# Layer-norm shift, engine assignment and early-event order reworked in the start-up phase, with smaller changes to constants and one gated-FFN sum

A Trainium2 kernel in Tile, reviewed for correctness before it was run.

## The reference

~~~python
import numpy as np
import jax
import jax.numpy as jnp
def _softmax(x, axis=-1):
    return jax.nn.softmax(x, axis=axis)
def _gelu(x):
    return jax.nn.gelu(x, approximate=True)
def _silu(x):
    return jax.nn.silu(x)
def _sigmoid(x):
    return jax.nn.sigmoid(x)
def _layernorm(x, axis=-1, eps=1e-05):
    m = jnp.mean(x, axis=axis, keepdims=True)
    v = jnp.var(x, axis=axis, keepdims=True)
    return (x - m) / jnp.sqrt(v + eps)
def _scatter_add(tgt, idx, src, axis=0):
    return tgt.at[idx].add(src)
def _segment_sum(src, seg, n):
    return jax.ops.segment_sum(src, seg, n)
kernel_name = 'mk_recurrent_d1_jaxref_r8_570c44'
def setup_inputs(seed: int=0):
    np.random.seed(seed)
    _w = jnp.asarray
    def _L0_attn_setup():
        import jax, jax.numpy as jnp
        import numpy as np
        BLOCK_H = 32
        BLOCK_W = 32
        N_FEAT = 512
        K_FEAT = 512
        key = jax.random.key(seed)
        k1, k2, k3 = jax.random.split(key, 3)
        data = jax.random.normal(k1, (4, 128, K_FEAT), dtype=jnp.float32)
        weight = jax.random.normal(k2, (N_FEAT, K_FEAT), dtype=jnp.float32) * 0.02
        nb, kb = (N_FEAT // BLOCK_H, K_FEAT // BLOCK_W)
        block_pattern = jax.random.randint(k3, (nb, kb), 0, 2, dtype=jnp.int32)
        mask = jnp.repeat(jnp.repeat(block_pattern, BLOCK_H, axis=0), BLOCK_W, axis=1)
        return {'data': data, 'weight': weight, 'mask': mask}
    _L0_attn_in = _L0_attn_setup()
    def _L0_ffn_setup():
        import jax, jax.numpy as jnp
        import numpy as np
        RMS_EPS = 1e-05
        key = jax.random.key(seed)
        k1, k2, k3, k4 = jax.random.split(key, 4)
        B, S, H, I = (1, 256, 512, 1792)
        x = jax.random.normal(k1, (B, S, H), dtype=jnp.float32)
        ln_w = jnp.ones((H,), dtype=jnp.float32)
        gate_w = jax.random.normal(k2, (I, H), dtype=jnp.float32) * 0.02
        up_w = jax.random.normal(k3, (I, H), dtype=jnp.float32) * 0.02
        down_w = jax.random.normal(k4, (H, I), dtype=jnp.float32) * 0.02
        return {'x': x, 'ln_w': ln_w, 'gate_w': gate_w, 'up_w': up_w, 'down_w': down_w}
    _L0_ffn_in = _L0_ffn_setup()
    _d = {'L0_attn_data': _L0_attn_in['data'], 'L0_attn_weight': _L0_attn_in['weight'], 'L0_attn_mask': _L0_attn_in['mask'], 'L0_ffn_ln_w': _L0_ffn_in['ln_w'], 'L0_ffn_gate_w': _L0_ffn_in['gate_w'], 'L0_ffn_up_w': _L0_ffn_in['up_w'], 'L0_ffn_down_w': _L0_ffn_in['down_w']}
    _x0 = _d['L0_attn_data']
    _d['L0_attn_data'] = jax.random.normal(jax.random.fold_in(jax.random.key(seed), 1), (2, 1024, 512), dtype=_x0.dtype)
    del _x0
    return _d
def reference(L0_attn_data, L0_attn_weight, L0_attn_mask, L0_ffn_ln_w, L0_ffn_gate_w, L0_ffn_up_w, L0_ffn_down_w):
    def _L0_attn_ref(data, weight, mask):
        import jax, jax.numpy as jnp
        import numpy as np
        BLOCK_H = 32
        BLOCK_W = 32
        N_FEAT = 512
        K_FEAT = 512
        N, K = weight.shape
        nb, kb = (N // BLOCK_H, K // BLOCK_W)
        block_mask = mask.reshape(nb, BLOCK_H, kb, BLOCK_W).astype(jnp.float32).sum(axis=(1, 3)) > 0
        elem_mask = jnp.repeat(jnp.repeat(block_mask, BLOCK_H, axis=0), BLOCK_W, axis=1)
        w_masked = weight * elem_mask.astype(weight.dtype)
        out = jnp.einsum('bsk,nk->bsn', data, w_masked)
        return out
    def _L0_ffn_ref(x, ln_w, gate_w, up_w, down_w):
        import jax, jax.numpy as jnp
        import numpy as np
        RMS_EPS = 1e-05
        var = jnp.mean(jnp.square(x), axis=-1, keepdims=True)
        nx = x * jax.lax.rsqrt(var + RMS_EPS) * ln_w
        g = jnp.einsum('bsh,ih->bsi', nx, gate_w)
        u = jnp.einsum('bsh,ih->bsi', nx, up_w)
        return jnp.einsum('bsi,hi->bsh', jax.nn.silu(g) * u, down_w)
    x = L0_attn_data
    xn = _layernorm(x, axis=-1)
    s = _L0_attn_ref(xn, L0_attn_weight, L0_attn_mask)
    g = _silu(_L0_ffn_ref(xn, L0_ffn_ln_w, L0_ffn_gate_w, L0_ffn_up_w, L0_ffn_down_w))
    x = x + s * g
    return x
~~~

## The kernel before

This version passed the check below.

~~~python
from contextlib import ExitStack
import concourse.bass as bass
import concourse.tile as tile
from concourse import mybir
from concourse.masks import make_identity
from concourse._compat import with_exitstack
F32 = mybir.dt.float32
I32 = mybir.dt.int32
AF = mybir.ActivationFunctionType
ALU = mybir.AluOpType
AX = mybir.AxisListType
P = 128
W = 512
BLK = 32
EPS = 1e-5
OUTER = (1, 2, 6, 5, 7, 3, 4)
@with_exitstack
def tile_masked_linear_gated_ffn(
    ctx: ExitStack,
    tc: tile.TileContext,
    x: bass.AP,
    x_t: bass.AP,
    ln_w: bass.AP,
    gu: bass.AP,
    wm: bass.AP,
    mask: bass.AP,
    down: bass.AP,
    out_t: bass.AP,
):
    nc = tc.nc
    NT, H = x.shape
    KC = H // P
    G = gu.shape[0]
    NTT = NT // W
    TT = W // P
    assert KC == 4 and NTT == 4
    h_dram = tc.dram_tile([7, G, 2, P, W], F32, name="h_dram")
    s_dram = tc.dram_tile([KC, NTT, P, W], F32, name="s_dram")
    rms_dram = tc.dram_tile([NT], F32, name="rms_dram")
    fac_dram = tc.dram_tile([2, 2, W], F32, name="fac_dram")
    acc_dram = tc.dram_tile([G + 1, P, 4, W], F32, name="acc_dram")
    dw_dram = tc.dram_tile([4, P, G, 256], F32, name="dw_dram")
    const = ctx.enter_context(tc.tile_pool(name="const", bufs=1))
    small = ctx.enter_context(tc.tile_pool(name="small", bufs=2))
    big = ctx.enter_context(tc.tile_pool(name="big", bufs=1))
    ps = ctx.enter_context(tc.tile_pool(name="ps", bufs=1, space=bass.MemoryType.PSUM))
    HD = {1: 0, 2: 1, 3: 2, 5: 3, 6: 4, 7: 5, 4: 6}
    events = []
    EARLY = {}
    def at(pos, fn, *args):
        events.append((pos, len(events), fn, args))
    RINGS = (("B1", 7), ("B2", 7), ("B6", 7), ("B5", 7), ("B7", 7), ("B3", 7), ("B4", 7),
             ("acc", 8), ("v5", 9), ("vc", 4), ("s5", 2), ("s2", 2),
             ("a1", 6), ("free", 3), ("q", 5), ("s", 4), ("c1", 4), ("tmp", 6))
    mem = big.tile([P, sum(n for _, n in RINGS), W], F32, tag="mem", name="mem")
    ring, first_slot = {}, {}
    for tag, n in RINGS:
        first_slot[tag] = sum(m for _, m in ring.values())
        ring[tag] = [0, n]
    F = first_slot
    def slot(tag, name=None):
        i, n = ring[tag]
        ring[tag][0] += 1
        return mem[:, first_slot[tag] + i % n, :]
    def slots(i, n):
        return mem[:, i : i + n, :]
    PSB = {"X": 3, "Y": 2, "Z": 1, "V": 2}
    def bank(tag, name):
        return ps.tile([P, W], F32, tag=tag, name=name, bufs=PSB[tag])
    def add(eng, o, a, b, op=ALU.add):
        eng.tensor_tensor(o, a, b, op)
    dve, pool, act = nc.vector, nc.gpsimd, nc.scalar
    lnw_sb = const.tile([P, KC], F32, tag="lnw", name="lnw_sb")
    eps2 = const.tile([P, 1], F32, tag="eps2", name="eps2")
    stat_0 = const.tile([P, 1], F32, tag="stat_0", name="stat_0")
    zero = const.tile([P, 1], F32, tag="zero", name="zero")
    ident = const.tile([P, P], F32, tag="ident", name="ident")
    blockones = const.tile([P, P], F32, tag="blockones", name="blockones")
    keep = const.tile([P, 4, 16], F32, tag="keep", name="keep")
    def constants():
        nc.gpsimd.memset(eps2, EPS * EPS)
        nc.vector.memset(zero, 0.0)
        make_identity(nc, ident)
        nc.scalar.activation(stat_0, eps2, AF.Sqrt)
        nc.vector.memset(blockones, 0.0)
        for b in range(P // BLK):
            nc.gpsimd.memset(blockones[b * BLK : (b + 1) * BLK, b * BLK : (b + 1) * BLK], 1.0)
    xt, raw, stat = {}, {}, {}
    agg = small.tile([P, NTT, TT, 2], F32, tag="agg", name="agg", bufs=1)
    fac = small.tile([P, 2, 2, TT], F32, tag="fac", name="fac", bufs=1)
    rms = small.tile([P, NTT, TT], F32, tag="rms", name="rms", bufs=1)
    def load_x(t):
        for i in range(TT):
            xt[t, i] = mem[:, first_slot[("B6", "vc", "v5", "B4")[t]] + i, :]
            nc.sync.dma_start(xt[t, i], x[(t * TT + i) * P : (t * TT + i + 1) * P, :])
    def stats(t, i):
        st = small.tile([P, 6], F32, tag="st", name=f"st_{t}_{i}")
        nc.vector.bn_stats(st, xt[t, i])
        nc.vector.bn_aggr(agg[:, t, i, :], st)
    shift = small.tile([P, 1], F32, tag="shift", name="shift", bufs=1)
    def stats_act(t, i):
        v, junk, s = xt[t, i], mem[:, F["q"], :], W ** -0.5
        nc.scalar.activation(junk, v, AF.Identity, scale=-s / W, accum_out=shift)
        nc.scalar.activation(junk, v, AF.Square, bias=shift, scale=s, accum_out=agg[:, t, i, 1:2])
        nc.scalar.mul(agg[:, t, i, 0:1], shift, -1.0 / s)
    def factors(t, i=0, n=TT):
        if t < 2:
            scl = small.tile([P, n], F32, tag="scl", name=f"scl_{t}_{i}", bufs=3)
            nb = small.tile([P, n], F32, tag="nb", name=f"nb_{t}_{i}", bufs=3)
        else:
            scl, nb = fac[:, t - 2, 0, :], fac[:, t - 2, 1, :]
        for k in range(n):
            stat[t, i + k] = (scl[:, k : k + 1], nb[:, k : k + 1])
        rows = slice(i, i + n)
        def last():
            nc.vector.reciprocal(scl, scl)
            nc.vector.scalar_tensor_tensor(nb, agg[:, t, rows, 0], -1.0, scl, ALU.mult, ALU.mult)
        return [lambda: nc.scalar.activation(scl, agg[:, t, rows, 1], AF.Sqrt, bias=eps2, scale=1.0 + EPS), last]
    def normalise(t, i, eng, cols=slice(0, W)):
        scl, nb = stat[t, i]
        v = xt[t, i][:, cols]
        if eng is not act:
            eng.tensor_scalar(v, v, scl, nb, ALU.mult, ALU.add)
            return
        nc.scalar.activation(v, v, AF.Identity, bias=nb, scale=scl)
    pt = {}
    def transpose(t, c, i, tag):
        if (t, c) not in pt:
            pt[t, c] = bank(tag, f"pt_{t}_{c}")
        nc.tensor.transpose(pt[t, c][:, i * P : (i + 1) * P], xt[t, i][:, c * P : (c + 1) * P], ident)
    def evacuate(t, c, eng):
        K, k, Hh, n = c // 2, c % 2, t // 2, t % 2
        tag = {(0, 0): "B1", (1, 0): "B2", (1, 1): "B3"}[K, Hh]
        r = slot("tmp" if (k, n) == (0, 1) else tag, f"raw_{c}_{t}")
        if eng is act:
            nc.scalar.copy(r, pt[t, c])
        else:
            nc.vector.tensor_copy(r, pt[t, c])
        raw[c, t] = r
    def rms_factor():
        def first():
            nc.vector.tensor_scalar_add(rms, agg[:, :, :, 1], EPS)
            nc.vector.reciprocal(rms, rms)
            nc.vector.tensor_mul(rms, agg[:, :, :, 1], rms)
            nc.vector.tensor_scalar_add(rms, rms, EPS)
        return [first, lambda: nc.scalar.activation(rms, rms, AF.Sqrt)]
    def rms_store():
        b = bank("V", "rms_rows")
        nc.tensor.transpose(b[: NTT * TT, :P], rms.rearrange("p t i -> p (t i)"), ident)
        rows = small.tile([NTT * TT, P], F32, tag="rows", name="rms_rows")
        nc.vector.tensor_copy(rows, b[: NTT * TT, :P])
        nc.sync.dma_start(rms_dram.rearrange("(i p) -> i p", p=P), rows)
    rms_bc = {}
    def rms_rows(t):
        rms_bc[t] = mem[:, F["a1"] + t, :]
        nc.sync.dma_start(rms_bc[t], rms_dram[t * W : (t + 1) * W].unsqueeze(0).to_broadcast([P, W]))
    u12, fac_bc = {}, {}
    def load_xt(t, c):
        K, k, n = c // 2, c % 2, t % 2
        v = mem[:, F["v5"] + 4 + 2 * n + k, :] if K == 0 else slot("tmp" if (k, n) == (0, 1) else "B3")
        (u12 if K == 0 else raw)[(k, n) if K == 0 else (c, t)] = v
        nc.sync.dma_start(v, x_t[c, t])
    def fac_rows(t):
        b = bank("V", f"fac_rows_{t}")
        nc.tensor.transpose(b[: 2 * TT, :P], fac[:, t - 2].rearrange("p f i -> p (f i)"), ident)
        rows = small.tile([2 * TT, P], F32, tag="rows", name=f"fac_sb_{t}")
        nc.scalar.copy(rows, b[: 2 * TT, :P])
        nc.sync.dma_start(fac_dram[t - 2].rearrange("f (i p) -> (f i) p", p=P), rows)
        for f in range(2):
            fac_bc[t, f] = mem[:, F["B6"] + 3 + 2 * (t - 2) + f, :]
            nc.sync.dma_start(fac_bc[t, f], fac_dram[t - 2, f].unsqueeze(0).to_broadcast([P, W]))
    def scale_xt(t, c, f):
        v = u12[c, t % 2] if c < 2 else raw[c, t]
        add(pool, v, v, fac_bc[t, f], (ALU.mult, ALU.add)[f])
    bblk, bop = {}, {}
    def outer_b(q, k, n, eng):
        B = lambda K, H_: raw[2 * K + k, 2 * H_ + n]
        if q in (1, 2, 3):
            bblk[q, k, n] = B(*{1: (0, 0), 2: (1, 0), 3: (1, 1)}[q])
            return
        o = mem[:, F["free"], :] if (q, k, n) == (4, 0, 1) else slot("tmp" if (k, n) == (0, 1) else f"B{q}")
        a, b, op = {
            7: lambda: (B(1, 1), u12[k, n], ALU.subtract),
            6: lambda: (bblk[7, k, n], B(0, 0), ALU.add),
            5: lambda: (B(1, 1), bblk[6, k, n], ALU.subtract),
            4: lambda: (B(1, 0), bblk[6, k, n], ALU.subtract),
        }[q]()
        if (q, k, n) in held:
            a, b = {7: (a, held[q, k, n]), 6: (a, held[q, k, n]), 5: (held[q, k, n], b)}[q]
        add(eng, o, a, b, op)
        bblk[q, k, n] = o
    held = {}
    def hold(key, v):
        held[key] = bank("V", "held_" + "_".join(map(str, key)))
        nc.scalar.copy(held[key], v())
    def outer_b_held(pos, lag, q, k, n):
        v = {7: lambda: u12[k, n], 6: lambda: raw[k, n], 5: lambda: raw[2 + k, 2 + n]}[q]
        at(pos - lag, hold, (q, k, n), v)
        at(pos, outer_b, q, k, n, dve)
    def inner_b_held(pos, lag, q, m):
        at(pos - lag, hold, (q, m), lambda: bblk[q, *{5: (0, 1), 6: (1, 1)}[m]])
        at(pos, inner_b, q, m, dve)
    def inner_b(q, m, eng):
        b11, b12, b21, b22 = (bblk.get((q, k, n)) for k in (0, 1) for n in (0, 1))
        if q in (1, 2):
            b11, b21, b22 = (raw.get((2 * (q - 1) + k, n)) for k, n in ((0, 0), (1, 0), (1, 1)))
        o = slot(f"B{q}", f"t{q}_{m}")
        if q in (1, 2):
            b12 = pt[1, 2 * (q - 1)]
            if m == 6:
                b22 = pt[1, 2 * (q - 1) + 1]
        a, b = {
            5: lambda: (b12, b11),
            6: lambda: (b22, bop[q, 5]),
            7: lambda: (b22, b12),
            4: lambda: (b21, bop[q, 6]),
        }[m]()
        add(eng, o, held.get((q, m), a), b, ALU.subtract)
        bop[q, m] = o
    def operand(q, m):
        if m in (1, 2, 3):
            k, n = {1: (0, 0), 2: (1, 0), 3: (1, 1)}[m]
            if q in (1, 2, 3):
                K, Hh = {1: (0, 0), 2: (1, 0), 3: (1, 1)}[q]
                return raw[2 * K + k, 2 * Hh + n]
            return bblk[q, k, n]
        return bop[q, m]
    BLOCKS = (6, 5, 7, 3, 4)
    aq, aop, wblk = {}, {}, {}
    def w_slots(g):
        return (F["s"], F["s"] + 5) if g % 2 else (F["q"], F["a1"] + 4)
    def load_a(g, K):
        aq[g, 0, K] = mem[:, F["a1"] + 2 * (g % 3) + K, :]
        nc.sync.dma_start(aq[g, 0, K], gu[g, 0, K] if g < G else wm[0, K])
    def scaled(o, a, g, K, eng=act, cs=(0, 1)):
        if g == G:
            if o is not a:
                nc.scalar.copy(o, a)
            return
        for c in cs:
            cols, w = slice(c * 256, (c + 1) * 256), lnw_sb[:, 2 * K + c : 2 * K + c + 1]
            if eng is pool:
                nc.gpsimd.tensor_scalar(o[:, cols], a[:, cols], w, zero, ALU.mult, ALU.add)
            else:
                nc.scalar.mul(o[:, cols], a[:, cols], w)
    def scale_a(g, K, eng=act, cs=(0, 1)):
        scaled(aq[g, 0, K], aq[g, 0, K], g, K, eng, cs)
    BLOCK = ((1, (1, 0)), (4, (1, 1)), (0, (0, 0)), (3, (0, 1)))
    def load_block(g, part=BLOCK):
        i, _ = w_slots(g)
        wblk[g] = [mem[:, i + k, :] for k in range(5)]
        for k, (R, K) in part:
            nc.sync.dma_start(wblk[g][k], gu[g, R, K] if g < G else wm[R, K])
    def outer_a(g):
        b = wblk[g]
        v = {}
        def in_bank(k, K):
            v[k] = bank("V", f"a{k}_{g}")
            scaled(v[k], b[k], g, K)
        return [lambda: scaled(b[2], b[1], g, 0), lambda: scaled(b[4], b[4], g, 1), lambda: in_bank(1, 0),
                lambda: in_bank(0, 0), lambda: add(dve, b[1], v[1], b[4]),
                lambda: add(dve, b[2], v[0], b[2], ALU.subtract), lambda: add(dve, b[0], b[1], v[0], ALU.subtract),
                lambda: in_bank(3, 1), lambda: add(dve, b[3], v[3], b[0], ALU.subtract)]
    mrows = {}
    def load_mask(R, K):
        mrows[R, K] = mem[:, F["q"] + 2 * R + K, :].bitcast(I32)
        nc.sync.dma_start(mrows[R, K], mask[R, K])
    mask_sums = small.tile([P, 4, 16], F32, tag="mask_sums", name="mask_sums", bufs=1)
    def mask_rows(R, K):
        nc.vector.tensor_reduce(mask_sums[:, 2 * R + K, :], mrows[R, K].rearrange("p (b j) -> p b j", j=BLK), AX.X, ALU.add)
    def mask_blocks():
        pm = bank("V", "pm")
        nc.tensor.matmul(pm[:, :64], blockones, mask_sums.rearrange("p a b -> p (a b)"), start=True, stop=True)
        nc.vector.tensor_scalar(keep.rearrange("p a b -> p (a b)"), pm[:, :64], 0.0, None, ALU.is_gt)
    def mask_a(v, R, K, eng=pool):
        v = v.rearrange("p (b j) -> p b j", j=BLK)
        k = keep[:, 2 * R + K, :].unsqueeze(2).to_broadcast([P, 16, BLK])
        eng.tensor_tensor(v, v, k, ALU.mult)
    def inner_a(g, part, k0=0, n=2):
        if part == 1:
            i, si, qs = F["a1"] + 2 * (g % 3), F["s"] + 2 * (g % 2), (1, 2)
        else:
            i, si, qs = *w_slots(g), BLOCKS
        a, s = slots(i + k0, n), slots(si + k0, n)
        a11, a21, a12, a22 = (a[:, :, k * P : (k + 1) * P] for k in range(4))
        s1, s2, s3, s4 = (s[:, :, k * P : (k + 1) * P] for k in range(4))
        for k in range(n):
            aop[g, qs[k0 + k]] = {1: a11[:, k], 2: a12[:, k], 3: s4[:, k], 4: a22[:, k],
                                  5: s1[:, k], 6: s2[:, k], 7: s3[:, k]}
        return [lambda: add(pool, s1, a21, a22), lambda: add(pool, s2, s1, a11, ALU.subtract),
                lambda: add(pool, s4, a12, s2, ALU.subtract), lambda: add(pool, s3, a11, a21, ALU.subtract)]
    def weights(g, q, m):
        if q < 3 and m in (1, 2, 4):
            return aq[g, 0, q - 1][:, {1: 0, 2: 2, 4: 3}[m] * P :][:, :P]
        return aop[g, q][m]
    def instance(j, g, q, prior, dest, after):
        st = {}
        seeded = j > 1
        def mm(m, tag, key, first):
            if first and key not in st:
                st[key] = bank("Y" if key == "z" and j == 1 else tag, f"{key}_{j}")
            nc.tensor.matmul(st[key], weights(g, q, m), operand(q, m), start=first and not (key == "z" and seeded),
                             stop=True, skip_group_check=True)
        def seed():
            if seeded:
                st["z"] = bank("Z", f"z_{j}")
                nc.scalar.copy(st["z"], st["x"])
            else:
                st["s1"] = slot("s2" if j else "s5", f"s1_{j}")
                if prior is None:
                    nc.scalar.copy(st["s1"], st["x"])
                else:
                    add(dve, st["s1"], st["x"], prior(0))
        def snap(key, name, i):
            s = st[name] = slot(name, f"{name}_{j}")
            if prior is None:
                nc.scalar.copy(s, st[key])
            else:
                add(dve, s, st[key], prior(i))
        def total(key, name, i):
            if key == "z" and not seeded:
                name = "s1"
            if name:
                add(dve, dest(i), st[key], st[name])
            elif prior is None:
                nc.scalar.copy(dest(i), st[key])
            else:
                add(dve, dest(i), st[key], prior(i))
        at(EARLY.get((j, 0), 7 * j + 1), seed)
        for off, m, tag, first, snapshot, out in (
            (0, 1, "X", True, None, None),
            (2, 5, "Y", True, ("s5", 3), None),
            (3, 2, "Z", True, None, (None, 0)),
            (4, 6, "X", False, ("s2", 1), None),
            (6, 3, "Y", False, None, ("s2", 1)),
            (8, 7, "X", False, None, ("s5", 3)),
            (12, 4, "X", False, None, (None, 2)),
        ):
            key, pos = tag.lower(), 7 * j + off
            at(EARLY.get((j, m), pos), mm, m, tag, key, first)
            if snapshot:
                at(pos + 1, snap, key, *snapshot)
            elif out:
                pos += 2.3 if prior is None and m == 2 and seeded else 1
                if m == 2:
                    pos = EARLY.get((j, "z"), pos)
                at(pos, total, key, *out)
                after(out[1], pos)
    def group(g, where):
        def tiles(i):
            return lambda k: mem[:, i + k, :]
        acc, v5, c1 = tiles(F["acc"] + 4 * (g % 2)), tiles(F["v5"] + 4 * (g % 2)), tiles(F["c1"] if g % 2 else F["vc"])
        vc = tiles(F["tmp"] + 2 if g % 2 else F["vc"])
        h11 = tiles(F["a1"])
        gate = {}
        def silu(key, t):
            gate[key] = bank("V", f"gate_{g}_{key[2]}")
            nc.scalar.activation(gate[key], t(), AF.Silu)
        hs, hpos = {}, {}
        def h_out(key, a, b, n):
            nc.vector.tensor_mul(a(), gate[key], b())
            hs[key] = a()
            q = {(0, 0): 1, (1, 0): 2, (1, 1): 3}.get(key[:2])
            if q:
                nc.sync.dma_start(h_dram[HD[q], g, n], a())
        def done(R, Hh, tiles):
            ready = {}
            def after(i, pos):
                r, n = divmod(i, 2)
                if g == G:
                    at(pos + 1, lambda: nc.sync.dma_start(s_dram[2 * R + r, 2 * Hh + n], tiles(i)))
                    return
                ready[i] = pos
                if n in ready and n + 2 in ready:
                    key = (R, Hh, n)
                    p = max(ready[n] + 1.2, ready[n + 2] - 0.5, SILU)
                    at(p, silu, key, lambda: tiles(n))
                    hpos[key] = max(p, ready[n + 2]) + (3.9 if key == (1, 1, 0) else 1.3)
                    at(hpos[key], h_out, key, lambda: tiles(n), lambda: tiles(n + 2), n)
            return after
        def summed(dst, src, into, then=None, engines=(pool,) * 4):
            def after(i, pos):
                at(pos + 1.2, lambda: add(engines[i], into(i), dst(i), src(i)))
                if then:
                    then(i, pos + 3.2)
            return after
        nothing = lambda i, pos: None
        setup = {
            1: (None, acc, nothing),
            2: (acc, c1, done(0, 0, c1)),
            6: (acc, acc, nothing),
            5: (None, v5, summed(v5, acc, vc)),
            7: (acc, acc, summed(v5, acc, v5, done(1, 1, v5), (dve, dve, pool, pool) if g < G else (pool,) * 4)),
            3: (vc, vc, done(0, 1, vc)),
            4: (acc, acc, done(1, 0, acc)),
        }
        for q in setup:
            instance(where[g, q], g, q, *setup[q])
        def h_sum(q, n, tile_of, a, b):
            o = hs[q, n] = tile_of()
            add(pool, o, hs[a + (n,)], hs[b + (n,)], ALU.subtract)
            nc.sync.dma_start(h_dram[HD[q], g, n], o)
        sums, rest = slots(F["acc"] + 4 * (g % 2), 4), 7 * where[g, BLOCKS[0]]
        at(7 * where[g, 1] + 15, lambda: nc.sync.dma_start(acc_dram[g], sums))
        at(rest - (14 if g else 6), lambda: nc.sync.dma_start(sums, acc_dram[g]))
        if g < G:
            def again():
                nc.sync.dma_start(slots(F["a1"], 2), h_dram[HD[1], g].rearrange("n p w -> p n w"))
                hs.update({(0, 0, n): h11(n) for n in range(2)})
            at(rest + 24, again)
            pos = 0
            for n in (1, 0):
                for q, t, i, a, b in ((5, vc, n + 2, (0, 1), (0, 0)), (7, v5, n + 2, (1, 1), (0, 1)),
                                      (6, vc, n, (1, 1), (5,))):
                    pos = max(pos, hpos[0, 1, n], hpos[1, 1, n]) + 1.45
                    at(pos, h_sum, q, n, lambda t=t, i=i: t(i), a, b)
            for n in (1, 0):
                pos = max(pos, hpos[1, 0, n]) + 1.45
                at(pos, h_sum, 4, n, lambda n=n: acc(n + 2), (1, 0), (6,))
    K3 = G // 2
    assert G == 2 * K3 + 1
    dq, ds, dh, dt = {}, {}, {}, {}
    def quad_d(i):
        return slots(i, 4).rearrange("p s w -> p (s w)")[:, : G * 256].rearrange("p (f w) -> p f w", w=256)
    def load_d(q, i):
        dq[q] = quad_d(i)
        src = {1: (0, 0), 2: (0, 1), 4: (1, 1)}.get(q)
        nc.sync.dma_start(dq[q], down[src] if src else dw_dram[(6, 3, 7, 5).index(q)])
    def outer_d(f):
        a = slots(F["a1"] + 2, 2).rearrange("p s w -> p (s w)").rearrange("p (b w) -> p b w", w=256)
        o = mem[:, F["v5"] + 8, :].rearrange("p (b w) -> p b w", w=256)
        (a11, a12, a21, a22), (s3, s1) = (a[:, b] for b in range(4)), (o[:, b] for b in range(2))
        def load():
            for b in range(4):
                nc.sync.dma_start(a[:, b], down[b // 2, b % 2, :, f])
        def store():
            nc.sync.dma_start(dw_dram[0:2, :, f].rearrange("b p w -> p b w"), a[:, 0:2])
            nc.sync.dma_start(dw_dram[2:4, :, f].rearrange("b p w -> p b w"), o)
        v = {}
        def in_bank():
            v[0] = bank("V", f"down_{f}").rearrange("p (b w) -> p b w", w=256)
            nc.scalar.copy(v[0], a[:, 0::2])
        return [load, in_bank, lambda: add(dve, s3, v[0][:, 0], a21, ALU.subtract), lambda: add(dve, s1, v[0][:, 1], a22),
                lambda: add(dve, a11, s1, v[0][:, 0], ALU.subtract), lambda: add(pool, a12, a12, a11, ALU.subtract), store]
    def inner_d(q, i):
        s = slots(i, 3).rearrange("p s w -> p (s w)").rearrange("p (m k w) -> p m k w", m=4, k=K3)
        a11, a21, a12, a22 = (dq[q][:, k : k + K3, r : r + P] for k in (0, K3) for r in (0, P))
        ds[q] = {5: s[:, 0], 6: s[:, 1], 3: s[:, 2], 7: s[:, 3], 1: a11, 2: a12, 4: a22}
        return [lambda: add(pool, s[:, 0], a21, a22), lambda: add(pool, s[:, 1], s[:, 0], a11, ALU.subtract),
                lambda: add(pool, s[:, 2], a12, s[:, 1], ALU.subtract), lambda: add(pool, s[:, 3], a11, a21, ALU.subtract)]
    def load_h(q, i, part):
        n, f0, f1 = part
        if n == 0 and f0 == 0:
            dh[q] = slots(i, 2 * G).rearrange("p (n f) w -> p n f w", n=2)
        nc.sync.dma_start(dh[q][:, n, f0:f1, :], h_dram[HD[q], f0:f1, n].rearrange("f p w -> p f w"))
    def inner_h(q, m, i):
        b11, b12, b21, b22 = (dh[q][:, n, k : k + K3, :] for k in (0, K3) for n in (0, 1))
        t = dt[q, m] = slots(i, K3)
        a, b = {5: lambda: (b12, b11), 6: lambda: (b22, dt[q, 5]),
                7: lambda: (b22, b12), 4: lambda: (b21, dt[q, 6])}[m]()
        add(dve, t, a, b, ALU.subtract)
    def first_h(q, k, i5, i7):
        st = {}
        def in_bank():
            st[0] = bank("V", f"h_{k}")
            nc.scalar.copy(st[0], dh[q][:, 1, k, :])
        def sums():
            for m, i in ((5, i5), (7, i7)):
                dt.setdefault((q, m), slots(i, K3))
            add(dve, dt[q, 5][:, k, :], st[0], dh[q][:, 0, k, :], ALU.subtract)
            add(dve, dt[q, 7][:, k, :], dh[q][:, 1, K3 + k, :], st[0], ALU.subtract)
        return in_bank, sums
    fin, at_later = {}, []
    def load_final(R, Hh, i, slot_s, slot_x):
        r, n = divmod(i, 2)
        t, m = 2 * Hh + n, 2 * R + r
        fin[m, t] = mem[:, slot_s, :], mem[:, slot_x, :]
        nc.sync.dma_start(fin[m, t][0], s_dram[m, t])
        s_tile = fin[m, t][0]
        at_later.append(lambda: nc.gpsimd.tensor_tensor(s_tile, s_tile, rms_bc[t], ALU.mult))
        nc.sync.dma_start(fin[m, t][1], x_t[m, t])
    def finish(R, Hh, i, y, pos, eng, part=slice(0, W), source=None):
        r, n = divmod(i, 2)
        t, m = 2 * Hh + n, 2 * R + r
        b = {}
        def silu():
            b[0] = bank("V", f"silu_{m}_{t}")
            nc.scalar.activation(b[0][:, part], y[:, part] if source is None else source(), AF.Silu)
        def last():
            add(eng, y[:, part], y[:, part], fin[m, t][1][:, part])
            nc.sync.dma_start(out_t[m * P : (m + 1) * P, t * W : (t + 1) * W][:, part], y[:, part])
        at(pos, silu)
        at(pos + 1.2, lambda: nc.vector.tensor_mul(y[:, part], b[0][:, part], fin[m, t][0][:, part]))
        at(pos + 2.2, last)
    def down_instance(o, q, where_, prior, dest, after):
        st = {}
        def mm(k, key, w, b, first):
            if first and key not in st:
                st[key] = bank(key[0].upper(), f"d{key}_{q}")
            nc.tensor.matmul(st[key], w(), b(), start=first and key != "z", stop=True, skip_group_check=True)
        last_set, parts = q == DOWN[-1], (slice(0, W // 2), slice(W // 2, 3 * W // 4), slice(3 * W // 4, W))
        def last_four(products):
            four = [(lambda k=k: ds[q][4][:, k, :], lambda k=k: dt[q, 4][:, k, :]) for k in range(K3)]
            four.append((lambda: dq[q][:, G - 1, P :], lambda: dh[q][:, 0, G - 1, :]))
            for part in parts:
                for w, b in four:
                    def one(w=w, b=b, part=part):
                        nc.tensor.matmul(st[part.start][:, part], w(), b()[:, part], start=False, stop=True,
                                         skip_group_check=True)
                    products.append((one, (part.stop - part.start) / W))
        def base_of_last():
            for part, tag in zip(parts, "XXY"):
                st[part.start] = bank(tag, f"part_{part.start}")
                add(dve, st[part.start][:, part], st["x"][:, part], prior(2)[:, part])
        products = []
        for m, key in ((1, "x"), (5, "y"), (6, "x"), (2, "z"), (None, "z"), (None, "v"), (7, "x"), (3, "y"), (None, "y"),
                       (4, "x"), (None, "x")):
            if m is None:
                r, n = {"z": (0, 0), "v": (1, 1), "y": (0, 1), "x": (1, 0)}[key]
                products.append((key, lambda r=r: dq[q][:, G - 1, r * P : (r + 1) * P],
                                 lambda n=n: dh[q][:, n, G - 1, :], key == "v"))
                continue
            if last_set and m == 4:
                last_four(products)
                break
            for k in range(K3):
                b = {1: lambda k=k: dh[q][:, 0, k, :], 2: lambda k=k: dh[q][:, 0, K3 + k, :],
                     3: lambda k=k: dh[q][:, 1, K3 + k, :]}.get(m, lambda k=k, m=m: dt[q, m][:, k, :])
                products.append((key, lambda k=k, m=m: ds[q][m][:, k, :], b, k == 0 and m in (1, 5)))
        assert len(products) == (33 if last_set else 25)
        pos = where_(21)
        for k, p in enumerate(products):
            if callable(p[0]):
                at(pos, p[0])
                pos += p[1]
            else:
                at(where_(k), mm, k, *p)
        def seed():
            st["z"] = bank("Z", f"dz_{q}")
            nc.scalar.copy(st["z"], st["x"])
        def snap(key, name, i):
            s = st[name] = slot(name)
            if prior is None:
                nc.scalar.copy(s, st[key])
            else:
                add(dve, s, st[key], prior(i))
        def total(key, i, name):
            if name:
                add(dve, dest(i), st[key], st[name])
            elif prior is None:
                nc.scalar.copy(dest(i), st[key])
            else:
                add(dve, dest(i), st[key], prior(i))
        at(where_(3), seed)
        at(where_(6), snap, "y", "s5", 3)
        at(where_(9), snap, "x", "s2", 1)
        at(where_(14), lambda: add(dve, st["s5"], st["v"], st["s5"]))
        for k, key, i, name in ((13, "z", 0, None), (17, "x", 3, "s5"), (21, "y", 1, "s2"), (25, "x", 2, None)):
            if last_set and k == 25:
                break
            if last_set and k == 21:
                for h in range(2):
                    part, pos = slice(h * W // 2, (h + 1) * W // 2), where_(k) + 0.4 * h
                    at(pos, lambda part=part: add(dve, dest(1)[:, part], st["y"][:, part], st["s2"][:, part]))
                    finish(1, 0, 1, dest(1), pos + 0.5, dve, part)
                continue
            at(where_(k), total, key, i, name)
            after(i, where_(k))
        if last_set:
            at(where_(17) + 0.1, base_of_last)
            for part, pos in zip(parts, (where_(23), where_(24), where_(25))):
                finish(1, 0, 2, yacc(2), pos, dve, part, lambda part=part: st[part.start][:, part])
    QUADS = ((0, 0), (1, 0), (0, 1), (1, 1))
    order = [(g, q) for g in range(G + 1) for q in (1, 2)]
    order += [(g, q) for g in range(G + 1) for q in BLOCKS]
    where = {gq: j for j, gq in enumerate(order)}
    N = len(order)
    END = 7 * N
    T = lambda us: (us - 14.0) / 0.86
    EARLY.update({(0, 1): T(9.6), (0, 2): T(10.4), (1, 1): T(12.1), (1, 2): T(13.0), (0, 0): T(15.3), (1, 0): 4.3,
                  (0, "z"): 2.2, (1, "z"): 4.5})
    SILU = 26.2
    at(T(-10), constants)
    at(T(-10), load_x, 0)
    at(T(-10), lambda: nc.scalar.dma_start(lnw_sb, ln_w))
    at(T(-10), lambda: nc.gpsimd.tensor_copy(mem[:, F["a1"], 0:1], xt[0, 0][:, 0:1]))
    at(T(-10), load_a, 0, 0)
    at(T(-10), load_x, 1)
    at(T(-10), load_a, 0, 1)
    at(T(10.2), lambda: nc.gpsimd.memset(mem[:, F["a1"] + 2, 0:1], 0.0))
    for K in range(2):
        at(T(10.21), load_a, 1, K)
    at(T(10.21), load_x, 2)
    for K in range(2):
        at(T(10.21), load_a, 2, K)
    at(T(10.21), load_x, 3)
    def plan(pos, step, todo):
        for i, fn in enumerate(todo):
            at(pos + step * i, fn)
    def warm(n, b):
        for _ in range(n):
            nc.tensor.matmul(b[:, :P], ident, ident, start=True, stop=True, skip_group_check=True)
    at(T(1.4), lambda: warm(18, bank("V", "idle")))
    plan(T(6.7), 0, factors(0))
    at(T(4.2), stats_act, 0, 1)
    for t, p, step in ((1, T(11.9), 0), (3, 23.2, 0.6), (2, 36.1, 1.2)):
        plan(p, step, factors(t))
    for us, i, h, eng in ((7.45, 3, 0, dve), (7.46, 2, 0, dve), (7.45, 0, 0, act), (7.95, 1, 0, act), (8.45, 0, 1, act), (7.47, 1, 1, dve),
                          (8.5, 2, 1, pool), (8.6, 3, 1, pool)):
        at(T(us), normalise, 0, i, eng, slice(h * W // 2, (h + 1) * W // 2))
    for us, i, cs in ((7.96, 3, (0,)), (7.97, 0, (0,)), (7.98, 2, (0,)), (7.99, 1, (0,)), (8.70, 3, (1,)), (8.71, 0, (1,)), (8.72, 2, (1,)),
                      (8.73, 1, (1,)), (9.25, 0, (2, 3)), (9.26, 1, (2, 3)), (9.7, 2, (2, 3)), (9.71, 3, (2,)), (9.72, 3, (3,))):
        for c in cs:
            at(T(us) + 0.0001 * c, transpose, 0, c, i, "XYYX"[c])
    for i in range(TT):
        if i != 1:
            at(T(3.7 + 0.82 * i), stats, 0, i)
        at(T(8.2 + 0.82 * i), stats, 1, i)
        for c in range(KC):
            at((T(14.35), T(14.8), T(15.25), 4.1)[c] + 0.06 * i, transpose, 1, c, (2, 0, 3, 1)[i], "XVVV"[c])
    for us, i, h, eng in ((12.3, 2, 0, dve), (12.4, 3, 0, dve), (12.5, 2, 1, dve), (12.4, 0, 0, act), (12.5, 1, 0, act),
                          (12.6, 0, 1, act), (12.6, 3, 1, pool), (12.7, 1, 1, pool)):
        at(T(us), normalise, 1, i, eng, slice(h * W // 2, (h + 1) * W // 2))
    at(T(6.0), scale_a, 0, 0, pool, (0,))
    at(T(8.7), scale_a, 0, 0, pool, (1,))
    at(T(10.3), scale_a, 0, 1, pool)
    for c in range(KC):
        at(T((8.95, 9.45, 11.2, 11.5)[c]), evacuate, 0, c, act)
        at((5.6, 2.09, 6.0, 5.05)[c], evacuate, 1, c, act)
    for pos, q, m, eng in ((1.1, 1, 5, dve), (1.87, 1, 6, dve), (2.56, 1, 7, dve), (3.95, 2, 5, dve), (2.7, 1, 4, pool),
                           (5.06, 2, 6, dve), (10.05, 2, 7, dve), (5.07, 2, 4, pool)):
        at(pos, inner_b, q, m, eng)
    for q in (1, 2):
        for k in (0, 1):
            for n in (0, 1):
                at(8, outer_b, q, k, n, None)
    at(5.1, scale_a, 1, 0)
    at(5.2, scale_a, 1, 1)
    for i in range(TT):
        at(14.0 + 2.5 * i, stats, 3, i)
        at(23.5 + 2.8 * i, stats, 2, i)
    plan(111.5, 1.2, rms_factor())
    for k, (t, c) in enumerate((t, c) for t in (3, 2) for c in (0, 2, 1, 3)):
        at(21.0 + 1.5 * k, load_xt, t, c)
    at(25.2, fac_rows, 3)
    at(40.8, fac_rows, 2)
    for n, p0 in ((1, 31), (0, 50)):
        t = 2 + n
        for off, c, f in ((0, 0, 0), (1.5, 2, 0), (3, 1, 0), (4.5, 3, 0), (9, 2, 1), (10.5, 3, 1)):
            at(p0 + off, scale_xt, t, c, f)
    for k in (0, 1):
        at(37 + 1.5 * k, outer_b, 7, k, 1, pool)
        at(43 + 1.5 * k, outer_b, 6, k, 1, pool)
        at(61 + k, outer_b, 4, k, 1, pool)
        at(67 + 1.3 * k, outer_b, 4, k, 0, pool)
    for pos, lag, q, k, n in ((51.0, 0.9, 5, 0, 1), (53.0, 0.9, 5, 1, 1), (57.2, 0.9, 7, 0, 0), (58.5, 0.9, 6, 0, 0), (60.3, 0.9, 7, 1, 0),
                              (61.4, 0.9, 6, 1, 0), (65.1, 1.0, 5, 0, 0), (66.3, 1.3, 5, 1, 0)):
        outer_b_held(pos, lag, q, k, n)
    for k in (0, 1):
        for n in (0, 1):
            at(73, outer_b, 3, k, n, None)
    for q, p in ((6, 68), (5, 75), (4, 81), (7, 96), (3, 118)):
        for off, m in ((0, 5), (3, 6)):
            if q in (7, 3):
                at(p + off, inner_b, q, m, dve)
            else:
                inner_b_held(p + off, 0.9, q, m)
        for off, m in ((5.5, 7), (7.5, 4)):
            at(p + off, inner_b, q, m, pool)
    todo = {}
    for g in range(G + 1):
        p, rest = 7 * where[g, 1], 7 * where[g, BLOCKS[0]]
        for K in range(2):
            if g > 2:
                at(p - 22, load_a, g, K)
            if g == G:
                at(p - (10.4, 7.3)[K], lambda K=K: mask_a(aq[G, 0, K], 0, K))
            elif g > 1:
                at(p - (10.4, 7.3)[K], scale_a, g, K)
        if g:
            plan(p - 7, 1, inner_a(g, 1))
        else:
            for us, fn in zip((10.0, 10.0, 12.5, 12.5), inner_a(0, 1, 0, 1)):
                at(T(us), fn)
            plan(2.75, 0, inner_a(0, 1, 1, 1))
        ahead = 2 if g == G else 0
        for part, pos in ((BLOCK, rest - 29),) if g < G else ((BLOCK[:1] + BLOCK[2:], rest - 36), (BLOCK[1:2], rest - 29.9)):
            at(pos, load_block, g, part)
        def block_sums(g=g):
            for k, fn in enumerate(outer_a(g)):
                todo[g, k] = fn
        at(rest - 20 - ahead, block_sums)
        if g == G:
            for k, (R, K) in BLOCK:
                at(rest - (22.2 if k == 4 else 25.8), lambda k=k, R=R, K=K: mask_a(wblk[G][k], R, K, pool if k == 4 else dve))
        for k, off in enumerate((-19.9, -19.3, -18.1, -17, -15.95, -15.94, -15.93, -15.3, -13.95)):
            at(rest + off - ahead, lambda g=g, k=k: todo[g, k]())
        plan(rest - 13, 2.5, inner_a(g, 2, 0, 5))
    for f in range(G):
        for off, fn in zip((8, 24.6, 26.05, 26.06, 26.07, 27.5, 30), outer_d(f)):
            at(7 * where[f, BLOCKS[0]] + off, fn)
    for i, (R, K) in enumerate(QUADS):
        at(15 + 1.2 * i, load_mask, R, K)
        at((46.1, 48.1, 50.2, 52.6)[i], mask_rows, R, K)
    at(79.5, mask_blocks)
    at(120, rms_store)
    for t in range(NTT):
        at(END + 13, rms_rows, t)
    for g in range(G + 1):
        group(g, where)
    taken = {p for p, _, fn, _ in events if fn.__name__ == "mm"}
    free = [p for p in range(END, END + 25 * 7 + 20) if p not in taken]
    DOWN = (1, 2, 6, 5, 7, 3, 4)
    def D(o):
        return lambda k: free[25 * o + k] if 25 * o + k < 25 * len(DOWN) else free[25 * o + k - 1] + 1
    H0, H1 = F["B1"], F["B6"]
    TS = [F["B7"] + K3 * k for k in range(5)]
    first_t = {5: F["q"] - 1, 7: F["vc"], 6: F["a1"], 4: TS[1]}
    b11, b12, b21, b22, e0, e1 = (0, 0, K3), (1, 0, K3), (0, K3, 2 * K3), (1, K3, 2 * K3), (0, G - 1, G), (1, G - 1, G)
    QD, later = (F["a1"] + 4, F["acc"], F["s"] + 5), {}
    for o, q in enumerate(DOWN):
        if o == 0:
            parts = [(p, 7 * where[min(k, 4) + 1, 6] + 11) for k, p in enumerate((b11, b12, b22, b21, e0, e1))]
        elif o == 1:
            parts = [(p, END - 22 + 7 * p[0]) for p in (b11, b21, e0, b12, b22, e1)]
        else:
            d = D(o - 2)
            parts = [(b11, d(4)), (b12, d(4) + 0.1), (b21, d(14)), (b22, d(21)), (e0, d(25) + 1), (e1, d(25) + 1.1)]
        for part, pos in parts:
            at(pos, load_h, q, (H0, H1)[o % 2], part)
        for k, m in enumerate((5, 6, 7, 4)):
            if o:
                at(D(o - 1)((3, 8, 12, 18)[k]) + 0.3, inner_h, q, m, TS[(4 * o + k + 3) % 5])
            elif m in (6, 4):
                at(END + {6: -1.95, 4: 7.5}[m], inner_h, q, m, first_t[m])
        if o == 0:
            for k in range(K3):
                in_bank, sums = first_h(q, k, first_t[5], first_t[7])
                at(END - 24.4 + 7 * k, in_bank)
                at(END - 22.95 + 7 * k, sums)
        at((END - 29.8, END - 14, END + 7)[o] if o < 3 else D(o - 2)(4), load_d, q, QD[o % 3])
        def weight_sums(q=q, i=F["q"] + 2 - 3 * (o % 2), o=o):
            for k, fn in enumerate(inner_d(q, i)):
                later[o, k] = fn
        for k in range(4):
            pos = END + (-6, -4.8, 2, 4)[k] if o == 0 else D(o - 1)(10) + 2.5 * k
            if k == 0:
                at(pos, weight_sums)
            at(pos, lambda o=o, k=k: later[o, k]())
    YACC, YV5, YC = F["v5"], F["v5"] + 4, F["vc"]
    yacc, yv5, yc = (lambda i, f=f: mem[:, f + i, :] for f in (YACC, YV5, YC))
    fin_slots = tuple(range(F["acc"] + 4, F["acc"] + 8)), tuple(range(F["tmp"] + 2, F["tmp"] + 6))
    for (R, Hh), pos in (((0, 0), [D(0)(16)] * 4), ((1, 1), [D(2)(8)] * 4),
                         ((0, 1), [D(4)(20), D(4)(24), D(5)(3), D(5)(7)]),
                         ((1, 0), [D(5)(18), D(5)(22), D(6)(1), D(6)(5)])):
        for i, p in zip((0, 3, 1, 2), pos):
            at(p, load_final, R, Hh, i, fin_slots[0][i], fin_slots[1][i])
            at(p + 9, lambda: at_later.pop(0)())
    def finishing(R, Hh, y, lag, eng):
        return lambda i, pos: finish(R, Hh, i, y(i), pos + lag, eng)
    def y_sum(into, lag, then=None):
        def after(i, pos):
            at(pos + 1.2, lambda: add(pool, into(i), yv5(i), yacc(i)))
            if then:
                then(i, pos + lag)
        return after
    setup = {
        1: (None, yacc, lambda i, pos: None),
        2: (yacc, yc, finishing(0, 0, yc, 1.2, pool)),
        6: (yacc, yacc, lambda i, pos: None),
        5: (None, yv5, y_sum(yc, 0)),
        7: (yacc, yacc, y_sum(yv5, 3.2, finishing(1, 1, yv5, 0, pool))),
        3: (yc, yc, finishing(0, 1, yc, 1.2, pool)),
        4: (yacc, yacc, finishing(1, 0, yacc, 1.2, dve)),
    }
    for o, q in enumerate(DOWN):
        down_instance(o, q, D(o), *setup[q])
    with tc.manual_schedule():
        for _, _, fn, args in sorted(events, key=lambda e: e[:2]):
            fn(*args)
def kernel(**inputs):
    import numpy as np
    import concourse.bacc as bacc
    from concourse.bass_utils import run_bass_kernel_spmd
    def a(name):
        return np.asarray(inputs[name])
    x = a("L0_attn_data")
    B, S, H = x.shape
    KC = H // P
    G = a("L0_ffn_gate_w").shape[0] // P // 2
    def quads(m):
        return m.reshape(2, 2, P, 2, 2, P).transpose(0, 3, 5, 4, 1, 2).reshape(2, 2, P, 4 * P)
    def gate_up(m):
        return m.reshape(2, G, P, 2, 2, P).transpose(1, 0, 3, 5, 4, 2)[:, :, :, :, :, None, :]
    gu = np.concatenate([gate_up(a("L0_ffn_gate_w")), gate_up(a("L0_ffn_up_w"))], axis=5)
    down = a("L0_ffn_down_w").reshape(2, 2, P, 2, G, P)
    laid = {
        "x": x.reshape(B * S, H),
        "x_t": x.reshape(-1, W, KC, P).transpose(2, 0, 3, 1),
        "ln_w": a("L0_ffn_ln_w").reshape(KC, P).T,
        "gu": gu.reshape(G, 2, 2, P, 4 * P),
        "wm": quads(a("L0_attn_weight")),
        "mask": quads(a("L0_attn_mask")),
        "down": down.transpose(0, 3, 5, 4, 1, 2).reshape(2, 2, P, G, 2 * P),
    }
    nc = bacc.Bacc("TRN2", target_bir_lowering=False, num_devices=1)
    arrays, args = {}, []
    for name, m in laid.items():
        m = np.ascontiguousarray(m)
        arrays[f"in_{name}"] = m
        args.append(
            nc.dram_tensor(f"in_{name}", m.shape, mybir.dt.from_np(m.dtype), kind="ExternalInput").ap()
        )
    args.append(nc.dram_tensor("out_0", (H, B * S), F32, kind="ExternalOutput").ap())
    with tile.TileContext(nc) as tc:
        tile_masked_linear_gated_ffn(tc, *args)
    r = run_bass_kernel_spmd(nc, [arrays], core_ids=[0])
    return r.results[0]["out_0"].T.reshape(B, S, H)
~~~

## The change

The change shortens the start of the kernel. VectorE normalises as `(x - mean) * scale` straight from `agg`, so it no longer waits for the bias tile `nb`. ScalarE computes its own bias for row tile 0 through `minus_mean` and `shift_act`, and the DVE product for `nb` is issued slightly later for the remaining users. Constants, half-tile normalisations, transposes and a few Pool sums are spread over engines and positions to balance the load.

~~~diff
--- before.py
+++ after.py
@@ -77,15 +77,15 @@
     ident = const.tile([P, P], F32, tag="ident", name="ident")
     blockones = const.tile([P, P], F32, tag="blockones", name="blockones")
     keep = const.tile([P, 4, 16], F32, tag="keep", name="keep")
     def constants():
-        nc.gpsimd.memset(eps2, EPS * EPS)
+        nc.vector.memset(eps2, EPS * EPS)
         nc.vector.memset(zero, 0.0)
         make_identity(nc, ident)
         nc.scalar.activation(stat_0, eps2, AF.Sqrt)
         nc.vector.memset(blockones, 0.0)
         for b in range(P // BLK):
-            nc.gpsimd.memset(blockones[b * BLK : (b + 1) * BLK, b * BLK : (b + 1) * BLK], 1.0)
+            (nc.vector, nc.gpsimd)[b % 2].memset(blockones[b * BLK : (b + 1) * BLK, b * BLK : (b + 1) * BLK], 1.0)
     xt, raw, stat = {}, {}, {}
     agg = small.tile([P, NTT, TT, 2], F32, tag="agg", name="agg", bufs=1)
     fac = small.tile([P, 2, 2, TT], F32, tag="fac", name="fac", bufs=1)
     rms = small.tile([P, NTT, TT], F32, tag="rms", name="rms", bufs=1)
@@ -102,8 +102,9 @@
         v, junk, s = xt[t, i], mem[:, F["q"], :], W ** -0.5
         nc.scalar.activation(junk, v, AF.Identity, scale=-s / W, accum_out=shift)
         nc.scalar.activation(junk, v, AF.Square, bias=shift, scale=s, accum_out=agg[:, t, i, 1:2])
         nc.scalar.mul(agg[:, t, i, 0:1], shift, -1.0 / s)
+    shifts = {}
     def factors(t, i=0, n=TT):
         if t < 2:
             scl = small.tile([P, n], F32, tag="scl", name=f"scl_{t}_{i}", bufs=3)
             nb = small.tile([P, n], F32, tag="nb", name=f"nb_{t}_{i}", bufs=3)
@@ -113,15 +114,29 @@
             stat[t, i + k] = (scl[:, k : k + 1], nb[:, k : k + 1])
         rows = slice(i, i + n)
         def last():
             nc.vector.reciprocal(scl, scl)
+            if t > 1:
+                shift(t)
+        def shift(t):
             nc.vector.scalar_tensor_tensor(nb, agg[:, t, rows, 0], -1.0, scl, ALU.mult, ALU.mult)
+        shifts[t] = shift
         return [lambda: nc.scalar.activation(scl, agg[:, t, rows, 1], AF.Sqrt, bias=eps2, scale=1.0 + EPS), last]
+    minus = small.tile([P, 2, 2], F32, tag="minus", name="minus", bufs=1)
+    def minus_mean(t):
+        nc.scalar.mul(minus[:, t, 0:1], agg[:, t, 0, 0:1], -1.0)
+    def shift_act(t):
+        scl, _ = stat[t, 0]
+        nc.scalar.activation(minus[:, t, 1:2], scl, AF.Identity, scale=minus[:, t, 0:1])
+        stat[t, 0] = scl, minus[:, t, 1:2]
     def normalise(t, i, eng, cols=slice(0, W)):
         scl, nb = stat[t, i]
         v = xt[t, i][:, cols]
-        if eng is not act:
-            eng.tensor_scalar(v, v, scl, nb, ALU.mult, ALU.add)
+        if eng is dve:
+            nc.vector.tensor_scalar(v, v, agg[:, t, i, 0:1], scl, ALU.subtract, ALU.mult)
+            return
+        if eng is pool:
+            nc.gpsimd.tensor_scalar(v, v, scl, nb, ALU.mult, ALU.add)
             return
         nc.scalar.activation(v, v, AF.Identity, bias=nb, scale=scl)
     pt = {}
     def transpose(t, c, i, tag):
@@ -389,9 +404,9 @@
             1: (None, acc, nothing),
             2: (acc, c1, done(0, 0, c1)),
             6: (acc, acc, nothing),
             5: (None, v5, summed(v5, acc, vc)),
-            7: (acc, acc, summed(v5, acc, v5, done(1, 1, v5), (dve, dve, pool, pool) if g < G else (pool,) * 4)),
+            7: (acc, acc, summed(v5, acc, v5, done(1, 1, v5), (dve, dve if g < G - 1 else pool, pool, pool) if g < G else (pool,) * 4)),
             3: (vc, vc, done(0, 1, vc)),
             4: (acc, acc, done(1, 0, acc)),
         }
         for q in setup:
@@ -604,25 +619,31 @@
     plan(T(6.7), 0, factors(0))
     at(T(4.2), stats_act, 0, 1)
     for t, p, step in ((1, T(11.9), 0), (3, 23.2, 0.6), (2, 36.1, 1.2)):
         plan(p, step, factors(t))
-    for us, i, h, eng in ((7.45, 3, 0, dve), (7.46, 2, 0, dve), (7.45, 0, 0, act), (7.95, 1, 0, act), (8.45, 0, 1, act), (7.47, 1, 1, dve),
+    at(T(5.0), minus_mean, 0)
+    at(T(7.44), shift_act, 0)
+    for us, t in ((7.455, 0), (12.35, 1)):
+        at(T(us), lambda t=t: shifts[t](t))
+    for us, i, h, eng in ((7.45, 3, 0, dve), (7.46, 2, 0, dve), (7.45, 0, 0, act), (7.46, 1, 0, pool), (7.95, 0, 1, act), (7.47, 1, 1, dve),
                           (8.5, 2, 1, pool), (8.6, 3, 1, pool)):
         at(T(us), normalise, 0, i, eng, slice(h * W // 2, (h + 1) * W // 2))
     for us, i, cs in ((7.96, 3, (0,)), (7.97, 0, (0,)), (7.98, 2, (0,)), (7.99, 1, (0,)), (8.70, 3, (1,)), (8.71, 0, (1,)), (8.72, 2, (1,)),
-                      (8.73, 1, (1,)), (9.25, 0, (2, 3)), (9.26, 1, (2, 3)), (9.7, 2, (2, 3)), (9.71, 3, (2,)), (9.72, 3, (3,))):
+                      (8.73, 1, (1,)), (8.80, 0, (2, 3)), (9.7, 1, (2, 3)), (9.71, 2, (2, 3)), (9.72, 3, (2,)), (9.73, 3, (3,))):
         for c in cs:
             at(T(us) + 0.0001 * c, transpose, 0, c, i, "XYYX"[c])
     for i in range(TT):
         if i != 1:
             at(T(3.7 + 0.82 * i), stats, 0, i)
         at(T(8.2 + 0.82 * i), stats, 1, i)
         for c in range(KC):
             at((T(14.35), T(14.8), T(15.25), 4.1)[c] + 0.06 * i, transpose, 1, c, (2, 0, 3, 1)[i], "XVVV"[c])
-    for us, i, h, eng in ((12.3, 2, 0, dve), (12.4, 3, 0, dve), (12.5, 2, 1, dve), (12.4, 0, 0, act), (12.5, 1, 0, act),
-                          (12.6, 0, 1, act), (12.6, 3, 1, pool), (12.7, 1, 1, pool)):
+    for us, i, h, eng in ((12.3, 2, 0, dve), (12.4, 3, 0, dve), (12.5, 2, 1, dve), (12.4, 0, 0, act), (12.5, 1, 0, pool),
+                          (12.6, 0, 1, act), (12.8, 3, 1, act), (12.7, 1, 1, pool)):
         at(T(us), normalise, 1, i, eng, slice(h * W // 2, (h + 1) * W // 2))
-    at(T(6.0), scale_a, 0, 0, pool, (0,))
+    at(T(11.85), minus_mean, 1)
+    at(T(12.35), shift_act, 1)
+    at(T(7.0), scale_a, 0, 0, pool, (0,))
     at(T(8.7), scale_a, 0, 0, pool, (1,))
     at(T(10.3), scale_a, 0, 1, pool)
     for c in range(KC):
         at(T((8.95, 9.45, 11.2, 11.5)[c]), evacuate, 0, c, act)
@@ -679,9 +700,9 @@
                 at(p - (10.4, 7.3)[K], scale_a, g, K)
         if g:
             plan(p - 7, 1, inner_a(g, 1))
         else:
-            for us, fn in zip((10.0, 10.0, 12.5, 12.5), inner_a(0, 1, 0, 1)):
+            for us, fn in zip((10.0, 10.0, 12.45, 12.9), inner_a(0, 1, 0, 1)):
                 at(T(us), fn)
             plan(2.75, 0, inner_a(0, 1, 1, 1))
         ahead = 2 if g == G else 0
         for part, pos in ((BLOCK, rest - 29),) if g < G else ((BLOCK[:1] + BLOCK[2:], rest - 36), (BLOCK[1:2], rest - 29.9)):
~~~

## The check

The check is the build for the chip, then a run in the instruction-level simulator with its race detector on. The run must end, and the outputs must be finite and agree with the reference within bounds. The ways it can end:

A. it passes
B. a data race: two accesses to the same memory (SBUF, PSUM or DRAM) that nothing orders, a PSUM bank conflict among them
C. a semaphore race: a wait that different increments can meet, or an increment or clear that is not ordered with a wait and can change what the wait sees
D. deadlock or hang: instructions wait on each other for ever, whether the build finds the cycle, the simulator stops, or the run times out
E. NaN or inf turns up in an output or on the way
F. wrong values: finite, but they differ from the reference by more than the check allows
G. a read of memory that was never written or still holds another tile's data, or an access out of bounds
H. the build refuses the kernel: no space, an operand or instruction that the hardware rules do not allow, or a check of the builder such as low-precision accumulation
I. the chip stops the program with an error

## The review, before the run

Events are emitted in sorted `(pos, index)` order under `tc.manual_schedule()`, and Tile derives every wait from that order. The main danger is therefore a consumer emitted before its producer.

**Bias chain, t=0 (least trusted place).**
- `stats(0, 0)` runs at T(3.7), and `minus_mean` at T(5.0) reads only `agg[:, 0, 0, 0:1]`.
- The remaining statistics end at T(6.16). Sqrt and reciprocal follow at T(6.7).
- `shift_act` at T(7.44) writes `minus[:, 0, 1:2]` and rebinds `stat[0, 0]`. The first ACT normalise comes after it at T(7.45).
- `shifts[0]` fills `nb` at T(7.455). The first reader of `nb` is the Pool normalise (1, 0) at T(7.46).
- The DVE normalise at T(7.45) precedes `nb`, but it now reads only `agg` and `scl`.

**Bias chain, t=1.**
- Statistics end at T(10.66), `minus_mean` is at T(11.85), and sqrt and reciprocal are at T(11.9).
- `shifts[1]` and `shift_act` share T(12.35). Either order works, since both only read `scl`.
- The DVE half at T(12.3) needs no `nb`. The ACT halves start at T(12.4). The ACT half (3, 1) at T(12.8) takes `nb` column 3, already written.

**Names.** `def shift(t)` is local to `factors`. `stats_act` still sees the outer tile `shift`. `factors(0)` and `factors(1)` are called while the plan is built, so `shifts` is filled before any event runs. For t>1, `last` still calls `shift(t)`, so `fac` receives both rows.

**Numerics.** `(v - mean) * scl` equals `v*scl - mean*scl`. ACT computes `scl * (-mean)`. For tile 1 the mean comes from `stats_act`: `shift` is `-s*mean`, and multiplying by `-1/s` restores it. Both pointer scalars are fp32.

**Coverage.** In each list all eight (i, h) pairs occur exactly once. For t=0: tile 0 is ACT/ACT, tile 1 Pool/DVE, tiles 2 and 3 DVE/Pool. For t=1: ACT/ACT, Pool/Pool, DVE/DVE, DVE/ACT.

**Transposes.** Columns c=0,1 need half 0, complete by T(7.46); their transposes start at T(7.96). Tile 0's c=2,3 at T(8.80) follow ACT at T(7.95). Tiles 1 to 3 start at T(9.7), after T(8.6). All 16 (c, i) pairs are present. The evacuations at T(11.2) and T(11.5) come last.

**PSUM slots.** The X order stays `pt_0_0`, `pt_0_3`, `x_0`, filling three slots. `x_1` at T(12.1) reuses the slot evacuated at T(8.95). Y holds `pt_0_1` and `pt_0_2` in two slots, and `z_1` at T(13.0) follows the T(9.45) evacuation. No tile waits for a release emitted later.

**Weights.** `scale_a(0, 0)` at T(7.0) and T(8.7) precedes the first matmul at T(9.6) and `inner_a` at T(10.0). Moving s4 and s3 to T(12.45) and T(12.9) keeps them after s2 and before positions 6 and 8, about T(19.2) and T(20.9).

**Constants.** Both `memset` engines write disjoint 32-partition blocks at starts 0, 32, 64 and 96, after the DVE zero fill. Tile orders each against that fill and against the matmul at 79.5. `eps2` precedes its Sqrt.

**Group sum.** For g=6, i=1 the add moves to Pool. Its operands `v5` and `acc` are slots of `mem` in SBUF, so the PSUM rule is respected. Position `pos + 1.2` is unchanged.

**Space.** `mem` takes 102 × 2048 = 208,896 bytes per partition. The Trainium skill's SBUF page leaves about 208 KiB usable, roughly 4,096 bytes more. The const and small pools come to about 3.2 KB, and `minus` adds 32 padded bytes. It fits.

**Same-engine dependencies.** ACT reading a bias it has just written already occurs in `stats_act`, whose `accum_out=shift` feeds `bias=shift`. Tile supplies that wait.

Chances: A 93%, B 2%, C 0.5%, D 1%, E 0.5%, F 1%, G 0.5%, H 1%, I 0.5%.

Forecast: A

## The result

The version passed the check. It also gave the right result on a Trainium2 chip.

## Which parts matter

Each of these was run through the same check:

- the change without its part at lines 81 to 81 (from `nc.gpsimd.memset(eps2, EPS * EPS)`) of the kernel before: passed the check

## Why

The change holds because the builder takes its waits from emission order, and every moved reader is still emitted after its writer. Events run in the order of `sorted(events, key=lambda e: e[:2])`, so the ordering question comes down to comparing positions.

**Bias tile `nb`, row group 0.** This is the riskiest place, because the product left `last` for `shifts[t]`.
- The order is: square root and reciprocal at T(6.7), `shift_act` at T(7.44), `shifts[0]` at T(7.455), and the first Pool reader `(7.46, 1, 0, pool)`.
- VectorE, which starts at T(7.45) before `nb` exists, no longer reads it. It uses `agg[:, t, i, 0:1], scl, ALU.subtract, ALU.mult`.
- ScalarE touches only tile 0 here, and `stat[t, 0] = scl, minus[:, t, 1:2]` has been rebound by then.
- The margin is 0.005 in the table's units. A Pool entry at 7.45 would have been emitted before the product, so it would read a tile not yet written. The expected failure is case G, E or H (not run).

**Row group 1.** `shifts[1]` and `shift_act` share T(12.35). Neither reads what the other writes, so the tie is harmless. The earlier DVE half at T(12.3) needs no bias. The readers of `nb` come at T(12.5), T(12.7) and T(12.8).

**Groups 2 and 3.** `fac_rows` transposes both rows of `fac`, and only `shift(t)`, called under `if t > 1:`, fills the second. Without those two lines that row would stay unwritten when TensorE reads it (not run).

**The tile `minus`.** Each group has its own pair of columns. Group 1 therefore overwrites nothing that group 0 still reads, although the tile has one buffer.

**Numbers.** `(v - mean) * scl` equals `v * scl + nb` with `nb = -mean * scl`. ScalarE forms the same bias as `scl` times `minus`. For tile 1 of group 0 the mean comes from `stats_act`, which writes it to `agg` by `nc.scalar.mul(agg[:, t, i, 0:1], shift, -1.0 / s)`, so the DVE form finds it there.

**Coverage and transposes.** Each list still holds every (tile, half) pair once. A pair listed twice would normalise in place twice, and one left out would pass raw data on; either gives wrong values (not run). Tile 0's transposes for c = 2, 3 moved up to T(8.80), after the ScalarE half at T(7.95). The other three tiles wait until T(9.7), after the Pool halves at T(8.5) and T(8.6).

**PSUM slots.** The first writes on tag X are `pt_0_0`, `pt_0_3`, `x_0`, `x_1`, `pt_1_0`, on three slots. `x_1` at T(12.1) and `pt_1_0` at T(14.35) follow the evacuations at T(8.95) and T(11.5). On tag Y, `z_1` at T(13.0) follows those at T(9.45) and T(11.2). No tile waits for a release emitted after it.

**Smaller moves.** s4 and s3 of `inner_a(0, 1, 0, 1)` are emitted at T(12.45) and T(12.9). Their products stand at positions 6 and 8, about T(19.2) and T(20.9). The Pool add at `g = 6`, `i = 1` keeps its position and works on SBUF slots of `mem`. The split `memset` writes disjoint 32-partition blocks after the zero fill.

The run without the first part, with `eps2` filled by Pool as before, also passed. So which of VectorE and Pool fills `eps2` makes no difference to this check. No other part was taken out for a run, and no timing is shown, so nothing says whether the change shortened the start.

## On a chip

This version also gave the right result on a Trainium2 chip, so the simulator's verdict is backed by a run on hardware. The Trainium skill's VectorE page reports stale reads on trn2 when a `[P, 1]` result feeds the next instruction with no wait; on ScalarE it names an accumulator output used as `scale`. `shift_act` followed by the ScalarE normalise is a similar shape, an ordinary output used as `bias`, and relies on the wait Tile adds. How often the chip run was repeated is not shown.

## The review in hindsight

The forecast was right. The deciding step was comparing producer and consumer positions for the split bias: "`shifts[0]` fills `nb` at T(7.455). The first reader of `nb` is the Pool normalise (1, 0) at T(7.46)", together with the remark that the earlier DVE normalise "reads only `agg` and `scl`". That closed group 0. The review's bullets for t=1 closed the same point for group 1, where `shifts[1]` at T(12.35) also stands behind the DVE half at T(12.3), a former reader of `nb`.

It also noted that `last` still calls `shift(t)` for t > 1, the easiest line to overlook, since those groups never go through `normalise`. The check that each (i, h) pair occurs exactly once covered the in-place update.

One small gap: the PSUM count for tag X stops at `x_1`. The next tile on that tag, `pt_1_0` at T(14.35), needs the slot of `pt_0_3`, evacuated at T(11.5). On tag Y the count likewise stops at `z_1`; `y_0` at position 2 needs the other slot, free since the evacuation at T(11.2). The conclusion that no tile waits for a later release is still correct, but on each tag it was stated before the next tile was counted.

## What to carry to other kernels

When a change splits a computed value off and emits it later, list every reader of that value with its position and check that each comes after the new write, including readers that reach the data by another path, as `fac_rows` does here. For in-place work divided among engines, check that each piece appears exactly once. Where PSUM tiles are first written in a new order or at new positions, carry the slot count through to the last tile that could reuse a moved slot.
